# A change to a kernel

A Trainium2 kernel in raw Bass. Each change is traced through the code before it is run; then its result is given, and at the end why.

## The inputs

From the reference program:

~~~python
kernel_name = 'mk_perceiver_d2_seqx_r8_18cf1c'
~~~

The reference program's inputs, by name, type and shape:

~~~text
x: float32 [1, 64, 256]
ctx_512: float32 [1, 6272, 64]
L0_xattn_Wq: float32 [256, 256]
L0_xattn_Wkv_expand: float32 [512, 64]
L0_xattn_Wout: float32 [256, 256]
L0_attn_gamma: float32 [256]
L0_attn_beta: float32 [256]
L0_attn_W_in: float32 [1024, 256]
L0_attn_W_out: float32 [256, 512]
L0_attn_dt: float32 [512]
L0_ffn_Wg: float32 [8, 256, 256]
L0_ffn_Wu: float32 [8, 256, 256]
L0_ffn_Wd: float32 [8, 256, 256]
L0_ffn_Ga: float32 [2, 256, 64]
L0_ffn_Gb: float32 [2, 64, 256]
L0_ffn_Ua: float32 [2, 256, 64]
L0_ffn_Ub: float32 [2, 64, 256]
L0_ffn_Da: float32 [2, 256, 64]
L0_ffn_Db: float32 [2, 64, 256]
L0_ffn_Wr: float32 [256, 8]
L0_ffn_temperature: float32 [1]
L1_xattn_Wq: float32 [2048, 256]
L1_xattn_w_kc_q: float32 [16, 128, 192]
L1_xattn_w_kc_kv: float32 [16, 128, 64]
L1_xattn_W_qr: float32 [16, 192, 64]
L1_xattn_W_kr: float32 [16, 64, 64]
L1_xattn_Wo: float32 [256, 2048]
L1_attn_W_attn: float32 [256, 768]
L1_attn_b_attn: float32 [768]
L1_attn_W_proj: float32 [256, 256]
L1_attn_b_proj: float32 [256]
L1_ffn_router_w: float32 [32, 256]
L1_ffn_w_gate: float32 [32, 256, 96]
L1_ffn_w_up: float32 [32, 256, 96]
L1_ffn_w_down: float32 [32, 96, 256]
~~~

## The kernel

This version passes the check below. Parts that the changes do not touch are left out, as marked.

~~~python
from contextlib import ExitStack
import math
import numpy as np
import concourse.bass as bass
from concourse import mybir
F32 = mybir.dt.float32
F32R = mybir.dt.float32r
BF16 = mybir.dt.bfloat16
ALU = mybir.AluOpType
ACT = mybir.ActivationFunctionType
AX = mybir.AxisListType.X
P = 128
S = 64
D = 256
DC = D // P
EPS = 1e-5
FMAX = float(np.finfo(np.float32).max)
HUGE = 1e30
A_HD, A_NH = 16, 16
B_INNER = 512
C_E, C_F, C_R, C_LORA = 8, 256, 64, 2
GOLDEN_CENTER = 1.0 / math.e
GOLDEN_LOWER = 0.5 - math.log(4.0 / 3.0)
GOLDEN_UPPER = 0.5
CTX, L = 6272, 64
NT = CTX // P
X_H, X_K, X_CQ, X_R = 16, 128, 192, 64
X_HALF = X_CQ // 2
E_HD, E_NH = 8, 32
F_E, F_K, F_I = 32, 8, 96
GRP = 2
GH = X_H // GRP
GQ = GH * S
QT = GQ // P
BODY = 7
NPASS = NT // BODY
KGROUPS = -(-NT // 4)
KEYS_FIRST = 4
KEYS_HALF = 8
KEYS_LAST = 11
CHUNK = BODY * P
HALF = CHUNK // 2
HALVES = ((0, 4), (4, BODY))
F_STEPS = F_E // 4
BANK = 512
C_ID, C_ADDA, C_CAPA, C_ADDE, C_CAPE, C_PAR, C_BLKA, C_BLKE, C_ROPE, C_ONE, C_NH = (
    0, 128, 192, 256, 320, 384, 386, 394, 410, 666, 667)
C_N = 672
def constants():
# ... lines 50 to 64 left out
    sin, cos = rope(S, X_CQ)
    for n, t in enumerate((cos[:, :X_HALF], cos[:, X_HALF:], sin[:, :X_HALF], sin[:, X_HALF:])):
        c[:X_HALF, C_ROPE + n * S:C_ROPE + (n + 1) * S] = t.T
    c[:, C_ONE] = 1.0
    c[:, C_NH] = -0.5
    return c
def rope(length, dim, each=2):
    inv = (1.0 / np.float32(10000.0) ** (np.arange(0, dim, 2, dtype=np.float32) / np.float32(dim)))
    f = np.arange(length, dtype=np.float32)[:, None] * inv.astype(np.float32)[None, :]
    return (np.repeat(np.sin(f), each, axis=-1).astype(np.float32),
            np.repeat(np.cos(f), each, axis=-1).astype(np.float32))
SLOT = (0, 1, 2, 0, 1, 2, 1)
SLOT_AGE = (4, 2, 4, 3, 3, 3, 2)
SPLIT = (0, 1, 2, 3, 0, 1, 2)
SPLIT_AGE = (3, 3, 3, 7, 4, 4, 4)
C_PAIR = (1, 2, 3, 0)
QK_BANK = (5, 3, 4, 5)
QHK_BANK = (6, 7)
QBIG_BANK = ((2, 3), (3, 0))
Q_BANK = (2, 3)
FOLDS_FIRST = 5
FOLD_BANK = (1, 2)
MAX_BANK = (6, 7, 4, 5)
LOW_POOL = (3, 4)
LAG = 2
MAX_AFTER = (1, 1, 1, 1, 1, 1, 2)
NORMS = ("a", "b", "b2", "c", "d", "e", "f")
def low_parts(g, i, j):
    if g == 0 and j in LOW_POOL:
        return "probs_low_pool", i * len(LOW_POOL) + (LOW_POOL.index(j) + 1)
    each = BODY - len(LOW_POOL)
    if g == 0:
        return "probs_low", i * each + (1 + sum(k not in LOW_POOL for k in range(j)))
    return "probs_low", i * BODY + (each * NPASS + j + 1)
W = dict(start=11, xT=4, d_xT=8, a_softmax=3, a_probs=3, a_o=2, a_oT=2, b_norm=10, b_gate=4, c_norm=13,
         max=7, next_max=5, q_rope=4, d_norm=10, max_row=1, den=4, e_norm=13, e_softmax=14, e_probs=1, e_o=2, e_oT=2, f_norm=11)
LOADS = dict(x=1, cst=1, actx=2, awkv=1, awq=1, awo=1, b=3, bw=2, cgu_first=1, lora=3, cgu=1, cdown=1, ctx=1,
             rope=1, wr=2, wo=2, wq=1, kcq=1, fwr=1, ebias=2, ew=2, fgu=1, fdown=1)
def build(nc, dram, out):
    with ExitStack() as ctx:
        base = -(-nc.sbuf_base // 64) * 64
        width = (nc.sbuf_usable_end - base) // 4 - 16
        ctx.enter_context(nc.sbuf_tensor("arena", [P, width], F32))
        def at(name, col, shape, dtype=F32):
            assert col + math.prod(shape[1:]) <= width, name
            return nc.alloc_sbuf_tensor_at(name, shape, dtype, offset=base + 4 * col)
        R1 = 0
        R2 = 12288
        R3 = 20480
# ... lines 114 to 117 left out
        R8 = 42368
        R9 = 45952
        R10 = 49024
        VEC = R10 + C_N + 3 * D + 2 * P
        WORK = VEC + 512
        l0_gu = at("l0_gu", R1, [P, DC, C_E, 2 * C_F])
        l0_down = at("l0_down", R1 + 8192, [P, DC, C_E, D])
        qhk = at("qhk", R1, [P, X_H, S])
        q_lo = at("q_lo", R1 + 1024, [X_HALF, X_H, S])
        q_hi = at("q_hi", R1 + 2048, [X_HALF, X_H, S])
        q_lo_sin = at("q_lo_sin", R1 + 3072, [X_HALF, X_H, S])
        q_hi_sin = at("q_hi_sin", R1 + 4096, [X_HALF, X_H, S])
        l1_gu = at("l1_gu", R1, [P, DC, F_E // 2, 4 * F_I])
        x_wq = at("x_wq", R2, [P, DC, X_H * X_K])
        x_kcq = at("x_kcq", R2 + 4096, [P, X_H, X_CQ])
        x_kckv = at("x_kckv", R2 + 7168, [P, X_H, L])
        l1_down = at("l1_down", R2, [F_I, F_E, D])
        x_wo = at("x_wo", R3, [P, X_H, D])
        att_a = dict(kbd=at("kbd_a", R4, [P, DC, 8, S]), sc=at("sc_a", R4 + 1024, [P, 8, S]),
                     pt=at("pt_a", R4 + 1536, [P, 4, P]))
        x_qk = at("x_qk", R4, [X_HALF, 2, X_H, L])
        e_w = at("e_w", R4, [P, DC, 3 * D])
        e_wp = at("e_wp", R4 + 1536, [P, DC, D])
        turned = at("turned", R5, [P, NT, L])
        a_wq = at("a_wq", R5 + 3136, [P, DC, D])
# ... lines 143 to 157 left out
        q_hh = at("q_hh", R7 + 3328, [P, X_H * S], F32R)
        q_lm = at("q_lm", R7 + 4352, [P, X_H * S], F32R)
# ... lines 160 to 197 left out
        rope_q = cst[0:X_HALF, C_ROPE:C_ROPE + 4 * S].rearrange("p (n s) -> p n s", n=4)
        used = [0]
        def cols(w, rows=P):
            used[0] += w
            assert used[0] <= 512
            return vec[0:rows, used[0] - w:used[0]]
# ... lines 204 to 218 left out
        ps = ctx.enter_context(nc.psum_tensor("ps", [P, 8 * BANK], F32))
        def bank(b, n=BANK, start=0, rows=slice(0, P)):
            return ps[rows, b * BANK + start:b * BANK + start + n]
        sems = {}
        def ev(name):
            if name not in sems:
                sems[name] = ctx.enter_context(nc.semaphore(name))
            return sems[name]
        def loaded(eng, name):
            eng.wait_ge(ev("ld_" + name), 16 * LOADS[name])
        steps = {"dve": 0}
        def mark(ins):
            steps["dve"] += 1
            ins.then_inc(ev("dve_step"), 1)
            return steps["dve"]
        def link(eng, ins):
            eng.wait_ge(ev("dve_step"), mark(ins))
# ... lines 236 to 242 left out
        def _(sp):
            def load(name, dst, src):
                sp.dma_start(dst, src).then_inc(ev("ld_" + name), 16)
            load("x", res[:, :], dram["x"])
            load("cst", cst[:, :], dram["cst"])
# ... lines 248 to 274 left out
            load("ebias", e_bp[:, :], dram["e_bp"].partition_broadcast(S))
            sp.wait_ge(ev("q_low"), GRP)
            sp.wait_ge(ev("wo_fold_psum"), X_H // 2)
            load("ew", e_w[:, :, :], dram["e_w"])
            load("ew", e_wp[:, :, :], dram["e_wp"])
# ... lines 280 to 285 left out
        def _(pool):
            def norm_scale(t):
                pool.wait_ge(ev("variance"), 1 + NORMS.index(t))
                pool.tensor_tensor(rstd, var_eps, cst[0:S, C_NH:C_NH + 1], ALU.pow).then_inc(ev("rstd"), 1)
            loaded(pool, "cst")
            norm_scale("a")
# ... lines 292 to 298 left out
            pool.tensor_tensor(kv[:, :, :].rearrange("p t (f e) -> p t f e", e=2), pairs,
                               cos.unsqueeze(3).broadcast_to([P, NT, half, 2]), ALU.mult).then_inc(ev("rope_cos"), 1)
            for a, b in ((0, half), (half, 0)):
                pool.tensor_tensor(
# ... lines 303 to 306 left out
                if a == 0:
                    norm_scale("c")
            pool.wait_ge(ev("rope_cos"), 1)
            pool.wait_ge(ev("rope_sin"), 2)
            pool.tensor_tensor(kv[:, :, 0:half], kv[:, :, 0:half], turned[:, :, 0:half],
                               ALU.subtract).then_inc(ev("roped"), 1)
            pool.tensor_tensor(kv[:, :, half:L], kv[:, :, half:L], turned[:, :, half:L],
                               ALU.add).then_inc(ev("roped"), 1)
            norm_scale("d")
            def stage_kv(g, i, half):
                a, b = HALVES[half]
                n = i * 2 + (g * 2 * NPASS + half)
                src = kv[:, bass.ds(i * BODY + a, b - a), :] if not isinstance(i, int) else \
                    kv[:, i * BODY + a:i * BODY + b, :]
                free = i * BODY + (g * NT - (BODY - b))
                if not isinstance(free, int) or free > 0:
                    pool.wait_ge(ev("weighted"), free)
                pool.tensor_copy(st_kv[:, a:b, :], src).then_inc(ev("kv_staging"), 1)
                pool.tensor_copy(st_kvh[:, a:b, 0:L], src).then_inc(ev("kv_staging"), 1)
                pool.wait_ge(ev("kv_staging"), 2 * n + 2)
                pool.tensor_tensor(st_kvl[:, a:b, 0:L], st_kv[:, a:b, :], st_kvh[:, a:b, 0:L].bitcast(F32),
                                   ALU.subtract).then_inc(ev("kv_staged"), 1)
            pool.wait_ge(ev("b_done"), 1)
            pool.memset(st_kvh[:, :, L:L + 1].bitcast(F32), 1.0).then_inc(ev("kv_ones"), 1)
            pool.memset(st_kvl[:, :, L:L + 1].bitcast(F32), 0.0).then_inc(ev("kv_ones"), 1)
            def pool_low(i, j):
                pool.wait_ge(ev("probs"), i * BODY + (j + 1))
                pool.tensor_tensor(probs_l[:, SPLIT[j], :], probs[:, SLOT[j], :], probs_h[:, SPLIT[j], :].bitcast(F32),
                                   ALU.subtract).then_inc(ev("probs_low_pool"), 1)
            stage_kv(0, 0, 0)
            stage_kv(0, 0, 1)
            for j in LOW_POOL:
                pool_low(0, j)
            with pool.Fori(1, NPASS) as i:
                stage_kv(0, i, 0)
                stage_kv(0, i, 1)
                for j in LOW_POOL:
                    pool_low(i, j)
            for half in range(2):
                stage_kv(1, 0, half)
            with pool.Fori(1, NPASS) as i:
                for half in range(2):
                    stage_kv(1, i, half)
            norm_scale("e")
            norm_scale("f")
        @block.scalar
        def _(act):
            def softmax_exp(t):
                sc, nh = att[t]["sc"], att[t]["nh"]
                for u in range(2):
                    hs = slice(u * nh // 2, (u + 1) * nh // 2)
                    act.wait_ge(ev(t + "_shifted"), u + 1)
                    act.activation(sc[:, hs, :], sc[:, hs, :], ACT.Exp).then_inc(ev(t + "_exp"), 1)
            def probs_turned(t):
                pairs = att[t]["nh"] // 2
                for u in range(2):
                    act.wait_ge(ev(t + "_probsT_psum"), u + 1)
                    act.activation(att[t]["pt"][:, u * pairs // 2:(u + 1) * pairs // 2, :],
                                   bank(6 + u, pairs // 2 * P).rearrange("p (j q) -> p j q", j=pairs // 2),
                                   ACT.Copy).then_inc(ev(t + "_probsT"), 1)
            act.wait_ge(ev("dt_min"), 1)
            act.activation(dt_e, dt_col, ACT.Exp, bias=dt_min, scale=-1.0).then_inc(ev("dt_exp"), 1)
# ... lines 369 to 373 left out
            for n in range(4):
# ... lines 375 to 378 left out
                act.activation(x_qk[:, n // 2, 8 * (n % 2):8 * (n % 2) + 8, :],
                               bank(QK_BANK[n], rows=slice(0, X_HALF)).rearrange("p (h d) -> p h d", h=8),
                               ACT.Copy).then_inc(ev("qk_fold"), 1)
            act.wait_ge(ev("c_logits"), 1)
            act.wait_ge(ev("temp_inv"), 1)
# ... lines 384 to 390 left out
            for j in range(C_E // 2):
                if j == C_E // 2 - 1:
                    act.wait_ge(ev("lora_x_psum"), 1)
                    act.activation(lora_x[:, :, :], bank(6, 2 * S).rearrange("p (q s) -> p q s", q=2),
                                   ACT.Copy).then_inc(ev("lora_x"), 1)
                act.wait_ge(ev("c_gu"), j + 1)
                act.activation(c_mid[:, j, :], bank(2 + j, C_F), ACT.Silu).then_inc(ev("c_silu"), 1)
            def keys_high(n):
                w = min(4, NT - 4 * n) * P
                act.wait_ge(ev("keysT"), n + 1)
                act.activation(keys[0:L, n * BANK:n * BANK + w], bank(n % 2, w, rows=slice(0, L)),
                               ACT.Copy).then_inc(ev("keys_high"), 1)
            for n in range(2):
                act.wait_ge(ev("c_midT_psum"), n + 1)
                act.activation(c_midT[:, 2 * n:2 * n + 2, :, :],
                               bank(2 + n).rearrange("p (j f q) -> p j f q", j=2, f=2),
                               ACT.Copy).then_inc(ev("c_midT"), 1)
            act.wait_ge(ev("lora_m_psum"), 1)
            act.activation(lora_m[:, :], bank(7, S), ACT.Copy).then_inc(ev("lora_m"), 1)
            for n in range(KEYS_HALF - 1):
                keys_high(n)
            for n in range(2):
                act.wait_ge(ev("qhk_psum"), n + 1)
                act.activation(qhk[:, 8 * n:8 * n + 8, :], bank(QHK_BANK[n]).rearrange("p (h s) -> p h s", h=8),
                               ACT.Copy).then_inc(ev("qhk"), 1)
                if n == 0:
                    for k in range(KEYS_HALF - 1, KEYS_LAST):
                        keys_high(k)
            def queries_high(g):
                q, at_q = bank(Q_BANK[g], GQ, rows=slice(0, L)), slice(g * GQ, (g + 1) * GQ)
                act.wait_ge(ev("q_psum"), g + 1)
                act.activation(q_hh[0:L, at_q], q, ACT.Copy).then_inc(ev("q_high"), 1)
                if g:
                    act.activation(q_hh[L:2 * L, at_q], q, ACT.Copy).then_inc(ev("q_high_twice"), 1)
            queries_high(0)
            for n in range(KEYS_LAST, KGROUPS):
                keys_high(n)
            for n in range(X_H // 2):
                if n == FOLDS_FIRST:
                    queries_high(1)
                act.wait_ge(ev("wo_fold_psum"), n + 1)
                act.activation(x_wo[0:L, 2 * n:2 * n + 2, :],
                               bank(FOLD_BANK[n % 2], rows=slice(0, L)).rearrange("p (h d) -> p h d", h=2),
                               ACT.Copy).then_inc(ev("wo_fold"), 1)
            act.preload_act_table(ACT.Exp)
            for g in range(GRP):
                def exps(i):
                    for j in range(BODY):
                        t = i * BODY + (g * NT + j)
                        scores = bank(1 + SLOT[j], GQ)
                        act.wait_ge(ev("scores"), t + 1)
                        if not (isinstance(t, int) and t < SPLIT_AGE[j]):
                            act.wait_ge(ev("weighted"), t + (1 - SPLIT_AGE[j]))
                        act.activation(probs_h[:, SPLIT[j], :], scores, ACT.Exp).then_inc(ev("probs_high"), 1)
                        if not (isinstance(t, int) and t < SLOT_AGE[j]):
                            last = j - SLOT_AGE[j]
                            if last >= 0:
                                name, n = low_parts(g, i, last)
                            elif isinstance(i, int) and i == 0:
                                name, n = low_parts(g - 1, NPASS - 1, last + BODY)
                            else:
                                name, n = low_parts(g, i - 1, last + BODY)
                            act.wait_ge(ev(name), n)
                        act.activation(probs[:, SLOT[j], :], scores, ACT.Exp).then_inc(ev("probs"), 1)
# ... lines 455 to 458 left out
                act.activation(ctx_un[:, g, :], bank(4 * g, GQ, rows=slice(0, L + 1)),
                               ACT.Copy).then_inc(ev("ctx_un"), 1)
            softmax_exp("e")
            probs_turned("e")
# ... lines 463 to 473 left out
        def _(dve):
            def norm(t, src, dst):
                link(dve, dve.bn_stats(stats, src))
                link(dve, dve.bn_aggr(mean_var, stats))
                dve.tensor_scalar(var_eps, mean_var[:, 1:2], EPS, None, ALU.add).then_inc(ev("variance"), 1)
                dve.wait_ge(ev("rstd"), 1 + NORMS.index(t))
                dve.tensor_scalar(dst, src, mean_var[:, 0:1], rstd, ALU.subtract,
                                  ALU.mult).then_inc(ev("norm"), 1)
            def turned_twice(t, b=0):
                dve.wait_ge(ev(t + "_xT_psum"), 1)
                src = bank(b, 2 * S).rearrange("p (c s) -> p c s", c=DC).unsqueeze(2)
                dve.tensor_copy(xT[:, :, :, :], src.broadcast_to([P, DC, 2, S])).then_inc(ev(t + "_xT"), 1)
            def head_blocks(t):
                a = att[t]
# ... lines 488 to 507 left out
            def queries(t):
                dve.wait_ge(ev(t + "_q_psum"), 1)
                if t == "e":
                    for c in range(DC):
                        dve.tensor_scalar(qT[:, c, :], bank(3, S, c * S), e_bias[:, c:c + 1], att[t]["scale"],
                                          ALU.add, ALU.mult).then_inc(ev(t + "_q"), 1)
                else:
                    dve.tensor_scalar(qT, bank(3, DC * S).rearrange("p (c s) -> p c s", c=DC), att[t]["scale"], None,
                                      ALU.mult).then_inc(ev(t + "_q"), 1)
            def softmax(t):
                a = att[t]
                nh, sc, hd = a["nh"], a["sc"], a["hd"]
                half = nh // 2
                def each(v, hs):
                    return v[:, hs].unsqueeze(2).broadcast_to([P, half, S])
                halves = (slice(0, half), slice(half, nh))
# ... lines 524 to 527 left out
                for u, hs in enumerate(halves):
                    dve.wait_ge(ev("dve_step"), capped[u])
                    link(dve, dve.tensor_reduce(row_max[:, hs], sc[:, hs, :], AX, ALU.max))
                    dve.tensor_tensor(sc[:, hs, :], sc[:, hs, :], each(row_max, hs),
                                      ALU.subtract).then_inc(ev(t + "_shifted"), 1)
                for u, hs in enumerate(halves):
                    dve.wait_ge(ev(t + "_exp"), u + 1)
# ... lines 535 to 543 left out
            def add_halves(done, count, b, last):
                dve.wait_ge(ev(done), count)
                link(dve, dve.tensor_tensor(res[:, :], bank(b, D, rows=slice(0, S)), res[:, :], ALU.add))
                ins = dve.tensor_tensor(res[:, :], bank(b, D, rows=slice(S, 2 * S)), res[:, :], ALU.add)
                if last:
                    ins.then_inc(ev("result"), 1)
                else:
                    link(dve, ins)
# ... lines 552 to 567 left out
            norm("b", res[:, :], nrm[:, :])
            dve.wait_ge(ev("norm"), 1 + NORMS.index("b"))
            norm("b2", nrm[:, :], nrm2[:, :])
            link(dve, dve.tensor_tensor(res[:, :], res[:, :], nrm[:, :], ALU.add))
            dve.wait_ge(ev("b_xT_psum"), 1)
            for c in range(DC):
                dve.tensor_scalar(xT[:, c, 0, :], bank(0, S, c * S), gamma[:, c:c + 1], beta[:, c:c + 1],
                                  ALU.mult, ALU.add).then_inc(ev("b_xT"), 1)
            proj = bank(1, 8 * S).rearrange("p (c s) -> p c s", c=8)
            dve.wait_ge(ev("b_proj"), 1)
            dve.tensor_scalar(b_clip[:, :, :], proj, -15.0, 15.0, ALU.max, ALU.min).then_inc(ev("b_clipped"), 1)
            link(dve, dve.tensor_tensor(b_z[:, :, :], proj[:, 0:4, :],
                                        dt_w.unsqueeze(2).broadcast_to([P, 4, S]), ALU.mult))
# ... lines 581 to 593 left out
            link(dve, dve.tensor_scalar(dist, inh, GOLDEN_CENTER, None, ALU.subtract))
            dve.scalar_tensor_tensor(dist, dist, -1.0, dist, ALU.mult, ALU.max).then_inc(ev("c_dist"), 1)
            dve.wait_ge(ev("c_zone"), 1)
            link(dve, dve.scalar_tensor_tensor(zone, inh, GOLDEN_UPPER, zone, ALU.is_le, ALU.mult))
# ... lines 598 to 610 left out
            link(dve, dve.tensor_scalar(no_expert, no_expert, -1.0, 1.0, ALU.mult, ALU.add))
            link(dve, dve.scalar_tensor_tensor(w_zone, w_zone, no_expert, left[:, 0:C_E], ALU.mult, ALU.add,
                                               accum_out=w_sum))
            link(dve, dve.tensor_scalar(w_sum, w_sum, 1e-8, None, ALU.max))
            link(dve, dve.reciprocal(w_sum, w_sum))
            for half in range(2):
# ... lines 617 to 619 left out
                dve.wait_ge(ev("c_silu"), j + 1)
                dve.scalar_tensor_tensor(c_mid[:, j, :], c_mid[:, j, :], w_c[:, C_PAIR[j]:C_PAIR[j] + 1], bank(2 + j, C_F, C_F),
                                         ALU.mult, ALU.mult).then_inc(ev("c_mid"), 1)
            def keys_low(n):
                w = min(4, NT - 4 * n) * P
                dve.wait_ge(ev("keys_high"), n + 1)
                dve.tensor_tensor(keys[L:2 * L, n * BANK:n * BANK + w], bank(n % 2, w, rows=slice(0, L)),
                                  keys[0:L, n * BANK:n * BANK + w].bitcast(F32),
                                  ALU.subtract).then_inc(ev("keys_low"), 1)
            for n in range(2):
                keys_low(n)
            add_halves("c_sum", 1, 4, False)
            def rotate(n):
                hs = slice(8 * n, 8 * n + 8)
                def tab(k):
                    return rope_q[:, k, :].unsqueeze(1).broadcast_to([X_HALF, 8, S])
                lo, hi = (bank(b, rows=slice(0, X_HALF)).rearrange("p (h s) -> p h s", h=8) for b in QBIG_BANK[n])
                dve.wait_ge(ev("qbig_psum"), n + 1)
                dve.tensor_tensor(q_lo[:, hs, :], lo, tab(0), ALU.mult).then_inc(ev("q_rot"), 1)
                dve.tensor_tensor(q_hi[:, hs, :], hi, tab(1), ALU.mult).then_inc(ev("q_rot"), 1)
                dve.tensor_tensor(q_hi_sin[:, hs, :], hi, tab(2), ALU.mult).then_inc(ev("q_rot"), 1)
                dve.tensor_tensor(q_lo_sin[:, hs, :], lo, tab(3), ALU.mult).then_inc(ev("q_rot"), 1)
                dve.wait_ge(ev("q_rot"), 4 * (n + 1))
                dve.tensor_tensor(q_lo[:, hs, :], q_lo[:, hs, :], q_hi_sin[:, hs, :],
                                  ALU.subtract).then_inc(ev("q_roped"), 1)
                dve.tensor_tensor(q_hi[:, hs, :], q_hi[:, hs, :], q_lo_sin[:, hs, :],
                                  ALU.add).then_inc(ev("q_roped"), 1)
            norm("d", res[:, :], nrm[:, :])
            turned_twice("d", 5)
            for n in range(2, KEYS_HALF + 1):
                keys_low(n)
            dve.memset(st_h1[L:L + 2, :].bitcast(F32), 1.0).then_inc(ev("st_ones"), 1)
            rotate(0)
            for n in range(KEYS_HALF + 1, KGROUPS):
                if n == KEYS_LAST:
                    dve.wait_ge(ev("q_high"), 1)
                    dve.tensor_copy(q_hh[L:2 * L, 0:GQ], q_hh[0:L, 0:GQ].bitcast(F32)).then_inc(ev("q_high_twice"), 1)
                keys_low(n)
            def queries_low(g):
                at_q = slice(g * GQ, (g + 1) * GQ)
                dve.wait_ge(ev("q_high"), g + 1)
                dve.tensor_tensor(q_lm[0:L, at_q], bank(Q_BANK[g], GQ, rows=slice(0, L)),
                                  q_hh[0:L, at_q].bitcast(F32), ALU.subtract).then_inc(ev("q_low"), 1)
            def stage(g, i, half):
                a, b = HALVES[half]
                src = bass.ds(i * CHUNK + a * P, (b - a) * P) if not isinstance(i, int) else \
                    slice(i * CHUNK + a * P, i * CHUNK + b * P)
                free = i * BODY + (g * NT - (BODY - b))
                if not isinstance(free, int) or free > 0:
                    dve.wait_ge(ev("scores"), free)
                dve.tensor_copy(st_hl[:, a * P:b * P], keys[:, src].bitcast(F32)).then_inc(ev("staged"), 1)
                dve.tensor_copy(st_h1[0:L, a * P:b * P], keys[0:L, src].bitcast(F32)).then_inc(ev("staged"), 1)
            def maximum(g, i, m):
                n = i * 2 * QT + (g * 2 * QT * NPASS + m)
                j, k = m // 2, m % 2
                dst = key_max[:, j, bass.ds(i * 2 + k, 1)] if not isinstance(i, int) else \
                    key_max[:, j, 2 * i + k:2 * i + k + 1]
                dve.wait_ge(ev("max_scores"), n + 1)
                dve.tensor_reduce(dst, bank(MAX_BANK[m % 4], HALF), AX, ALU.max).then_inc(ev("key_max"), 1)
            def low(g, i, j):
                if g == 0 and j in LOW_POOL:
                    return
                t = i * BODY + (g * NT + j)
                dve.wait_ge(ev("probs"), t + 1)
                dve.tensor_tensor(probs_l[:, SPLIT[j], :], probs[:, SLOT[j], :],
                                  probs_h[:, SPLIT[j], :].bitcast(F32), ALU.subtract).then_inc(ev("probs_low"), 1)
            def shift(g):
                dve.wait_ge(ev("key_max"), (g + 1) * 2 * QT * NPASS)
                link(dve, dve.tensor_reduce(q_max[:, :], key_max[:, :, :], AX, ALU.max))
                link(dve, dve.tensor_copy(q_max_split[:, :, 0], q_max[:, :]))
                dve.tensor_tensor(q_max_split[:, :, 1], q_max[:, :], q_max_split[:, :, 0].bitcast(F32),
                                  ALU.subtract).then_inc(ev("q_max"), 1)
                dve.wait_ge(ev("q_max_row"), g + 1)
                dve.tensor_scalar(q_lm[L:L + 2, g * GQ:(g + 1) * GQ], bank(5, GQ, rows=slice(L, L + 2)), -1.0,
                                  None, ALU.mult).then_inc(ev("q_shift"), 1)
            def invert_sums(g):
                dve.wait_ge(ev("den_psum"), g + 1)
                if g:
                    dve.wait_ge(ev("den_row"), g)
                dve.reciprocal(den_inv[:, 0:QT], bank(5, QT)).then_inc(ev("den_inv"), 1)
            def weigh(g):
                dve.wait_ge(ev("den_row"), g + 1)
                dve.tensor_tensor(ctx_n[:, g, :], bank(6, GQ, rows=slice(0, L)), ctx_un[0:L, g, :],
                                  ALU.mult).then_inc(ev("ctx_n"), 1)
            for m in range(4):
                maximum(0, 0, m)
            queries_low(0)
            rotate(1)
            for m in range(4, 4 * QT):
                maximum(0, m // (2 * QT), m % (2 * QT))
            queries_low(1)
            with dve.Fori(2, NPASS) as i:
                for m in range(2 * QT):
                    maximum(0, i, m)
            stage(0, 0, 0)
            shift(0)
            for g in range(GRP):
                def turn(i):
                    m = 0
                    for j in range(BODY):
                        if j == 1:
                            stage(g, i, 1)
                        if j == 5:
                            if not (isinstance(i, int) and i == NPASS - 1):
                                stage(g, i + 1, 0)
                            elif g + 1 < GRP:
                                stage(g + 1, 0, 0)
                        low(g, i, j)
                        if g + 1 < GRP:
                            for _ in range(MAX_AFTER[j]):
                                maximum(g + 1, i, m)
                                m += 1
                        if g and isinstance(i, int) and i == 0:
                            if j == 3:
                                invert_sums(g - 1)
                            if j == 4:
                                weigh(g - 1)
# ... lines 737 to 781 left out
        def _(pe):
            def keep_warm(n, b):
                for _ in range(n):
                    pe.matmul(bank(b), warm_data[:, :], warm_data[:, :].unsqueeze(1).broadcast_to([P, BANK // P, P]),
                              start=True, stop=True)
            def turn_x(t, src, norm, b=0, warm=(0, 7)):
                pe.wait_ge(ev("norm"), 1 + NORMS.index(norm))
                for c in range(DC):
                    ins = pe.transpose(bank(b, S, c * S), src[:, c * P:(c + 1) * P], ident[0:S, 0:S])
                ins.then_inc(ev(t + "_xT_psum"), 1)
                keep_warm(*warm)
            def mask_scores(t):
                add = cst[:, att[t]["add"]:att[t]["add"] + S].unsqueeze(1).broadcast_to([P, BANK // S, S])
                for k in range(att[t]["nh"] * S // BANK):
                    pe.matmul(bank(4 + k), ident, add, start=True, stop=False)
            def small_attention(t):
                a = att[t]
                nh, hd, pt = a["nh"], a["hd"], a["pt"]
                pairs = nh // 2
                pe.wait_ge(ev(t + "_q"), DC if t == "e" else 1)
                for c in range(DC):
                    pe.wait_ge(ev(t + "_kbd"), c + 1)
# ... lines 804 to 837 left out
            def fold_keys(n):
                half, hh = n // 2, n % 2
                r = slice(hh * S, hh * S + S)
                loaded(pe, "wr")
                for h in range(8):
                    ins = pe.matmul(bank(QK_BANK[n], L, h * L, rows=slice(0, X_HALF)),
                                    x_wqr[r, h, half * X_HALF:(half + 1) * X_HALF], x_wkr[r, h, :],
                                    start=True, stop=True)
                ins.then_inc(ev("qk_fold_psum"), 1)
# ... lines 847 to 919 left out
            def turn_keys(n):
                if n >= 2:
                    pe.wait_ge(ev("keys_low"), n - 1)
                for t in range(4 * n, min(4 * n + 4, NT)):
                    ins = pe.transpose(bank(n % 2, P, (t % 4) * P, rows=slice(0, L)), kv[:, t, :], ident)
                ins.then_inc(ev("keysT"), 1)
# ... lines 926 to 955 left out
            for n in range(2, KEYS_FIRST):
                turn_keys(n)
                if n == 3:
                    keep_warm(W["d_norm"], 6)
            turn_x("d", nrm, "d", 5, warm=(W["d_xT"], 7))
            loaded(pe, "wq")
            pe.wait_ge(ev("d_xT"), 1)
            def first_queries(g, keys):
                for h in range(GH):
                    for d in range(DC):
                        col = (g * GH + h) * X_K
                        ins = pe.matmul(bank(QHK_BANK[g], S, h * S), x_wq[:, d, col:col + X_K], xT[:, d, 0, :],
                                        start=(d == 0), stop=(d == DC - 1))
                    if h == GH - 1:
                        ins.then_inc(ev("qhk_psum"), 1)
                    if h % 2 and keys + h // 2 < (KEYS_LAST if g else KEYS_HALF):
                        turn_keys(keys + h // 2)
            def wide_queries(g):
                pe.wait_ge(ev("qhk"), g + 1)
                for h in range(GH):
                    for half in range(2):
                        ins = pe.matmul(bank(QBIG_BANK[g][half], S, h * S, rows=slice(0, X_HALF)),
                                        x_kcq[:, g * GH + h, half * X_HALF:(half + 1) * X_HALF],
                                        qhk[:, g * GH + h, :], start=True, stop=True)
                ins.then_inc(ev("qbig_psum"), 1)
            def last_queries(g):
                pe.wait_ge(ev("q_roped"), 2 * (g + 1))
                for h in range(g * GH, (g + 1) * GH):
                    for half, q in ((0, q_lo), (1, q_hi)):
                        ins = pe.matmul(bank(Q_BANK[g], S, (h % GH) * S, rows=slice(0, L)), x_qk[:, half, h, :],
                                        q[:, h, :], start=(half == 0), stop=(half == 1))
                ins.then_inc(ev("q_psum"), 1)
            first_queries(0, KEYS_FIRST)
            turn_keys(KEYS_HALF)
            loaded(pe, "kcq")
            wide_queries(0)
            first_queries(1, KEYS_HALF + 1)
            last_queries(0)
            for n in range(KEYS_LAST, KGROUPS):
                turn_keys(n)
            pe.wait_ge(ev("qhk"), 2)
            def max_scores(g, i, m):
                n = i * 2 * QT + (g * 2 * QT * NPASS + m)
                j, k = m // 2, m % 2
                if not isinstance(n, int) or n >= 4:
                    pe.wait_ge(ev("key_max"), n - 3)
                src = bass.ds(i * CHUNK + k * HALF, HALF) if not isinstance(i, int) else \
                    slice(i * CHUNK + k * HALF, i * CHUNK + (k + 1) * HALF)
                pe.matmul(bank(MAX_BANK[m % 4], HALF), q_hh[:, g * GQ + j * P:g * GQ + (j + 1) * P], keys[:, src],
                          start=True, stop=True).then_inc(ev("max_scores"), 1)
            def max_row(g):
                pe.wait_ge(ev("q_max"), g + 1)
                for j in range(QT):
                    ins = pe.matmul(bank(5, P, j * P, rows=slice(L, L + 2)), q_max_split[:, j, :].bitcast(F32), ident,
                                    start=True, stop=True)
                ins.then_inc(ev("q_max_row"), 1)
            def sums(g):
                pe.wait_ge(ev("ctx_un"), g + 1)
                for n in range(QT):
                    ins = pe.matmul(bank(5, 1, n), ctx_un[L:L + 1, g, n * P:(n + 1) * P],
                                    cst[L:L + 1, C_ONE:C_ONE + 1], start=True, stop=True)
                ins.then_inc(ev("den_psum"), 1)
            def sums_row(g):
                pe.wait_ge(ev("den_inv"), g + 1)
                for j in range(QT):
                    ins = pe.matmul(bank(6, P, j * P, rows=slice(0, L)), den_inv[:, j:j + 1].broadcast_to([P, L]), ident,
                                    start=True, stop=True)
                ins.then_inc(ev("den_row"), 1)
            def output(g):
                pe.wait_ge(ev("ctx_n"), g + 1)
                for h in range(GH):
                    r = slice((h % 2) * S, (h % 2) * S + S)
                    ins = pe.matmul(bank(7, D, rows=r), ctx_n[:, g, h * S:(h + 1) * S], x_wo[0:L, g * GH + h, :],
                                    start=(g == 0 and h < 2), stop=(g == GRP - 1 and h >= GH - 2))
                ins.then_inc(ev("d_sum"), 1)
            def fold_output(n):
                if n >= 2:
                    pe.wait_ge(ev("wo_fold"), n - 1)
                for h in range(2):
                    ins = pe.matmul(bank(FOLD_BANK[n % 2], D, h * D, rows=slice(0, L)), x_kckv[:, 2 * n + h, :],
                                    x_wo[:, 2 * n + h, :], start=True, stop=True)
                ins.then_inc(ev("wo_fold_psum"), 1)
            pe.wait_ge(ev("q_high"), 1)
            pe.wait_ge(ev("q_high_twice"), 1)
            for m in range(4):
                max_scores(0, 0, m)
            pe.wait_ge(ev("keys_low"), KGROUPS)
            wide_queries(1)
            loaded(pe, "wo")
            pe.wait_ge(ev("q_low"), 1)
            for k in range(FOLDS_FIRST):
                fold_output(k)
                if 4 + k < 2 * QT:
                    max_scores(0, 0, 4 + k)
            for m in range(2):
                max_scores(0, 1, m)
            last_queries(1)
            for m in range(2, 4):
                max_scores(0, 1, m)
            for k in range(FOLDS_FIRST, X_H // 2):
                max_scores(0, 1, k - 1)
                fold_output(k)
            max_scores(0, 1, 2 * QT - 1)
            with pe.Fori(2, NPASS) as i:
                for m in range(2 * QT):
                    max_scores(0, i, m)
            pe.wait_ge(ev("wo_fold"), X_H // 2)
            pe.wait_ge(ev("q_low"), GRP)
            keep_warm(W["max"], 1)
            max_row(0)
            keep_warm(W["max_row"], 1)
            for g in range(GRP):
                at_q = slice(g * GQ, (g + 1) * GQ)
                def weight(t, i, j, first, last):
                    acc, p_h, p_l = bank(4 * g, GQ, rows=slice(0, L + 1)), probs_h[:, SPLIT[j], :], probs_l[:, SPLIT[j], :]
                    pe.wait_ge(ev("probs_high"), t + 1)
                    pe.matmul(acc, st_kvh[:, j, :], p_h, start=first, stop=False)
                    pe.matmul(acc, st_kvl[:, j, :], p_h, start=False, stop=False)
                    name, n = low_parts(g, i, j)
                    pe.wait_ge(ev(name), n)
                    pe.matmul(acc, st_kvh[:, j, :], p_l, start=False, stop=last).then_inc(ev("weighted"), 1)
                def scores_begin(i, j):
                    t = i * BODY + (g * NT + j)
                    if j in (0, 4):
                        pe.wait_ge(ev("staged"), i * 4 + (g * 4 * NPASS + (2 if j == 0 else 4)))
                    if not (isinstance(t, int) and t < SLOT_AGE[j]):
                        pe.wait_ge(ev("probs"), t + (1 - SLOT_AGE[j]))
                    pe.matmul(bank(1 + SLOT[j], GQ), st_hl[:, j * P:(j + 1) * P], q_hh[:, at_q], start=True, stop=False)
                def passes(i):
                    first = isinstance(i, int) and i == 0
                    m = 0
                    for j in range(BODY):
# ... lines 1088 to 1092 left out
                        if not (first and j < LAG):
                            if (j - LAG) % BODY in (0, 4):
                                pe.wait_ge(ev("kv_staged"), i * 2 + (g * 2 * NPASS + (1 if j == LAG else 2)))
                            weight(t - LAG, i if j >= LAG else i - 1, (j - LAG) % BODY, first and j == LAG, False)
                        if g + 1 < GRP:
# ... lines 1098 to 1118 left out
                if g + 1 < GRP:
                    pe.wait_ge(ev("key_max"), (g + 2) * 2 * QT * NPASS - 3)
                    keep_warm(W["next_max"], 6)
                    max_row(g + 1)
# ... lines 1123 to 1153 left out
            def gate_up(u):
                if u >= 2:
                    pe.wait_ge(ev("f_mid"), 2 * u - 2)
                for d in range(DC):
                    for e in range(2):
                        ins = pe.matmul(bank(2 + u % 2, 4 * F_I, rows=slice(e * S, e * S + S)), xT[:, d, 0, :],
                                        l1_gu[:, d, 2 * u + e, :], start=(d == 0), stop=(d == DC - 1))
                ins.then_inc(ev("f_gu"), 1)
            def turn_mid(u):
                if u >= 2:
                    pe.wait_ge(ev("f_midT"), u - 1)
                for j in range(2):
                    pe.wait_ge(ev("f_mid"), 2 * u + j + 1)
                    ins = pe.transpose(bank(6 + u % 2, P, j * P, rows=slice(0, F_I)), f_mid[:, u % 2, j, :], ident)
                ins.then_inc(ev("f_midT_psum"), 1)
            def down(u):
                pe.wait_ge(ev("f_midT"), u + 1)
                for j in range(2):
                    for e in range(2):
                        ins = pe.matmul(bank(0, D, rows=slice(e * S, e * S + S)), f_midT[:, u % 2, j, e * S:e * S + S],
                                        l1_down[:, 4 * u + 2 * j + e, :], start=(u + j == 0),
                                        stop=(u == F_STEPS - 1 and j == 1))
                ins.then_inc(ev("f_down"), 1)
# ... lines 1177 to 1184 left out
def kernel(**inputs):
# ... lines 1186 to 1188 left out
    def rows(w):
        return w.reshape((w.shape[0] // P, P) + w.shape[1:]).swapaxes(0, 1)
    def halves(w):
        n = w.shape[0] // 2
        return w.reshape(2, n, *w.shape[1:]).transpose(0, 2, 1, 3).reshape(2 * w.shape[1], n, w.shape[2])
# ... lines 1194 to 1235 left out
    dram = {k: nc.dram_tensor(k, v.shape, F32, kind="ExternalInput").ap() for k, v in data.items()}
    out = nc.dram_tensor("out", (S, D), F32, kind="ExternalOutput").ap()
# ... lines 1238 to 1241 left out
~~~

## The check

Each version is built for the chip and then run in the instruction-level simulator with its race detector on. The run must end, and the outputs must be finite and agree with the reference within bounds. A version can fail by a data race, a semaphore race, a deadlock, NaN or inf, wrong values, a read of memory that it has not written, or a refusal by the build. The simulator fills memory that was never written with NaN and refuses most reads of bytes that still belong to an earlier tile. The race detector takes semaphore waits and drains, with what follows from them, as order. Queue order serves between TensorE's matmuls and transposes, except in the row-tile case below; on another engine it does not order a compute instruction's write after an earlier compute instruction's read, whatever the distance. It also counts as data races, when nothing orders them, two engines on one PSUM bank and 32-partition quadrant, reads included; two matmuls from different row tiles of one tiling mode into one bank and quadrant; and two Pool instructions in which different Q7 cores both read or both write the same 16 partitions, the cores being counted from each operand's start partition. A wait on an engine's compute instruction covers its earlier compute instructions. Most reads of SBUF or PSUM bytes last written under another tensor's name are refused, padding included.

## Change 1, to the kernel above

~~~diff
--- before.py
+++ after.py
@@ -82,7 +82,6 @@
 QHK_BANK = (6, 7)
 QBIG_BANK = ((2, 3), (3, 0))
 Q_BANK = (2, 3)
-FOLDS_FIRST = 5
 FOLD_BANK = (1, 2)
 MAX_BANK = (6, 7, 4, 5)
 LOW_POOL = (3, 4)
@@ -97,7 +96,7 @@
         return "probs_low", i * each + (1 + sum(k not in LOW_POOL for k in range(j)))
     return "probs_low", i * BODY + (each * NPASS + j + 1)
 W = dict(start=11, xT=4, d_xT=8, a_softmax=3, a_probs=3, a_o=2, a_oT=2, b_norm=10, b_gate=4, c_norm=13,
-         max=7, next_max=5, q_rope=4, d_norm=10, max_row=1, den=4, e_norm=13, e_softmax=14, e_probs=1, e_o=2, e_oT=2, f_norm=11)
+         max=6, next_max=5, q_rope=4, d_norm=10, max_row=1, den=4, e_norm=13, e_softmax=14, e_probs=1, e_o=2, e_oT=2, f_norm=11)
 LOADS = dict(x=1, cst=1, actx=2, awkv=1, awq=1, awo=1, b=3, bw=2, cgu_first=1, lora=3, cgu=1, cdown=1, ctx=1,
              rope=1, wr=2, wo=2, wq=1, kcq=1, fwr=1, ebias=2, ew=2, fgu=1, fdown=1)
 def build(nc, dram, out):
@@ -127,6 +126,7 @@
         q_hi = at("q_hi", R1 + 2048, [X_HALF, X_H, S])
         q_lo_sin = at("q_lo_sin", R1 + 3072, [X_HALF, X_H, S])
         q_hi_sin = at("q_hi_sin", R1 + 4096, [X_HALF, X_H, S])
+        q_wide = at("q_wide", R1 + 5120, [X_HALF, 2, GH, S])
         l1_gu = at("l1_gu", R1, [P, DC, F_E // 2, 4 * F_I])
         x_wq = at("x_wq", R2, [P, DC, X_H * X_K])
         x_kcq = at("x_kcq", R2 + 4096, [P, X_H, X_CQ])
@@ -335,6 +335,17 @@
                                    ALU.subtract).then_inc(ev("probs_low_pool"), 1)
             stage_kv(0, 0, 0)
             stage_kv(0, 0, 1)
+            hs = slice(GH, 2 * GH)
+            pool.wait_ge(ev("q_wide"), 2)
+            for dst, half, k in ((q_lo, 0, 0), (q_hi_sin, 1, 2), (q_hi, 1, 1), (q_lo_sin, 0, 3)):
+                pool.tensor_tensor(dst[:, hs, :], q_wide[:, half, :, :],
+                                   rope_q[:, k, :].unsqueeze(1).broadcast_to([X_HALF, GH, S]),
+                                   ALU.mult).then_inc(ev("q_rot_pool"), 1)
+            pool.wait_ge(ev("q_rot_pool"), 4)
+            pool.tensor_tensor(q_lo[:, hs, :], q_lo[:, hs, :], q_hi_sin[:, hs, :],
+                               ALU.subtract).then_inc(ev("q_roped"), 1)
+            pool.tensor_tensor(q_hi[:, hs, :], q_hi[:, hs, :], q_lo_sin[:, hs, :],
+                               ALU.add).then_inc(ev("q_roped"), 1)
             for j in LOW_POOL:
                 pool_low(0, j)
             with pool.Fori(1, NPASS) as i:
@@ -425,13 +436,17 @@
             queries_high(0)
             for n in range(KEYS_LAST, KGROUPS):
                 keys_high(n)
+            act.wait_ge(ev("qbig_psum"), 2)
+            for half in range(2):
+                act.activation(q_wide[:, half, :, :],
+                               bank(QBIG_BANK[1][half], rows=slice(0, X_HALF)).rearrange("p (h s) -> p h s", h=GH),
+                               ACT.Copy).then_inc(ev("q_wide"), 1)
             for n in range(X_H // 2):
-                if n == FOLDS_FIRST:
-                    queries_high(1)
                 act.wait_ge(ev("wo_fold_psum"), n + 1)
                 act.activation(x_wo[0:L, 2 * n:2 * n + 2, :],
                                bank(FOLD_BANK[n % 2], rows=slice(0, L)).rearrange("p (h d) -> p h d", h=2),
                                ACT.Copy).then_inc(ev("wo_fold"), 1)
+            queries_high(1)
             act.preload_act_table(ACT.Exp)
             for g in range(GRP):
                 def exps(i):
@@ -629,17 +644,17 @@
             for n in range(2):
                 keys_low(n)
             add_halves("c_sum", 1, 4, False)
-            def rotate(n):
-                hs = slice(8 * n, 8 * n + 8)
+            def rotate():
+                hs = slice(0, GH)
                 def tab(k):
-                    return rope_q[:, k, :].unsqueeze(1).broadcast_to([X_HALF, 8, S])
-                lo, hi = (bank(b, rows=slice(0, X_HALF)).rearrange("p (h s) -> p h s", h=8) for b in QBIG_BANK[n])
-                dve.wait_ge(ev("qbig_psum"), n + 1)
+                    return rope_q[:, k, :].unsqueeze(1).broadcast_to([X_HALF, GH, S])
+                lo, hi = (bank(b, rows=slice(0, X_HALF)).rearrange("p (h s) -> p h s", h=GH) for b in QBIG_BANK[0])
+                dve.wait_ge(ev("qbig_psum"), 1)
                 dve.tensor_tensor(q_lo[:, hs, :], lo, tab(0), ALU.mult).then_inc(ev("q_rot"), 1)
                 dve.tensor_tensor(q_hi[:, hs, :], hi, tab(1), ALU.mult).then_inc(ev("q_rot"), 1)
                 dve.tensor_tensor(q_hi_sin[:, hs, :], hi, tab(2), ALU.mult).then_inc(ev("q_rot"), 1)
                 dve.tensor_tensor(q_lo_sin[:, hs, :], lo, tab(3), ALU.mult).then_inc(ev("q_rot"), 1)
-                dve.wait_ge(ev("q_rot"), 4 * (n + 1))
+                dve.wait_ge(ev("q_rot"), 4)
                 dve.tensor_tensor(q_lo[:, hs, :], q_lo[:, hs, :], q_hi_sin[:, hs, :],
                                   ALU.subtract).then_inc(ev("q_roped"), 1)
                 dve.tensor_tensor(q_hi[:, hs, :], q_hi[:, hs, :], q_lo_sin[:, hs, :],
@@ -649,7 +664,7 @@
             for n in range(2, KEYS_HALF + 1):
                 keys_low(n)
             dve.memset(st_h1[L:L + 2, :].bitcast(F32), 1.0).then_inc(ev("st_ones"), 1)
-            rotate(0)
+            rotate()
             for n in range(KEYS_HALF + 1, KGROUPS):
                 if n == KEYS_LAST:
                     dve.wait_ge(ev("q_high"), 1)
@@ -689,6 +704,8 @@
                 link(dve, dve.tensor_copy(q_max_split[:, :, 0], q_max[:, :]))
                 dve.tensor_tensor(q_max_split[:, :, 1], q_max[:, :], q_max_split[:, :, 0].bitcast(F32),
                                   ALU.subtract).then_inc(ev("q_max"), 1)
+                if g == 0:
+                    stage(0, 0, 0)
                 dve.wait_ge(ev("q_max_row"), g + 1)
                 dve.tensor_scalar(q_lm[L:L + 2, g * GQ:(g + 1) * GQ], bank(5, GQ, rows=slice(L, L + 2)), -1.0,
                                   None, ALU.mult).then_inc(ev("q_shift"), 1)
@@ -704,14 +721,12 @@
             for m in range(4):
                 maximum(0, 0, m)
             queries_low(0)
-            rotate(1)
             for m in range(4, 4 * QT):
                 maximum(0, m // (2 * QT), m % (2 * QT))
             queries_low(1)
             with dve.Fori(2, NPASS) as i:
                 for m in range(2 * QT):
                     maximum(0, i, m)
-            stage(0, 0, 0)
             shift(0)
             for g in range(GRP):
                 def turn(i):
@@ -1043,19 +1058,12 @@
             wide_queries(1)
             loaded(pe, "wo")
             pe.wait_ge(ev("q_low"), 1)
-            for k in range(FOLDS_FIRST):
+            for k in range(X_H // 2):
                 fold_output(k)
-                if 4 + k < 2 * QT:
-                    max_scores(0, 0, 4 + k)
-            for m in range(2):
+                max_scores(0, 0, 4 + k) if 4 + k < 2 * QT else max_scores(0, 1, 4 + k - 2 * QT)
+            for m in range(4, 2 * QT):
                 max_scores(0, 1, m)
             last_queries(1)
-            for m in range(2, 4):
-                max_scores(0, 1, m)
-            for k in range(FOLDS_FIRST, X_H // 2):
-                max_scores(0, 1, k - 1)
-                fold_output(k)
-            max_scores(0, 1, 2 * QT - 1)
             with pe.Fori(2, NPASS) as i:
                 for m in range(2 * QT):
                     max_scores(0, i, m)
~~~

### Trace

1. The diff, in order.
   - `FOLDS_FIRST` is deleted and `W["max"]` goes from 7 to 6.
   - New SBUF name `q_wide` at R1+5120, shape [96, 2, 8, 64], 1024 columns.
   - Pool: after the two `stage_kv(0, 0, *)` calls, it waits `q_wide` 2, does four products into heads 8..15 (`q_rot_pool`), then two combines (`q_roped`).
   - ACT: waits `qbig_psum` 2, copies banks 3 and 0 to `q_wide`, runs all eight folds, then `queries_high(1)`.
   - DVE: `rotate()` handles heads 0..7 only; `rotate(1)` is removed; `stage(0, 0, 0)` moves into `shift(0)`.
   - PE: all eight folds are interleaved with max scores, then the rest of pass 1, then `last_queries(1)`.

2. `q_wide` space. It covers R1+5120 to R1+6144, after `q_hi_sin`, which ends at R1+5120, and below R2 = R1+12288. It overlies `l0_gu` (8192 columns). ACT writes it only after `qbig_psum` 2, which PE signals after its layer-c matmuls. ACT writes [96, 8, 64] for half 0 and half 1, and Pool reads exactly those bytes under the same name. `l1_gu` overlies it later. The visible SP queue waits `q_low` 2, which follows `q_psum` 2, hence `q_roped` 4, hence all Pool reads. The `fgu` load itself is in left-out lines, so its place is not guessed.

3. Legality on Pool. The Trainium skill says GpSimd cannot access PSUM. The Pool operands are `q_wide`, `rope_q` and the `q_*` tiles, all SBUF and F32, all starting at partition 0 with 96 rows, so each Q7 core works on its own partitions. The combines wait `q_rot_pool` 4, which completes all four products. The pairs are lo·tab0 − hi·tab2 and hi·tab1 + lo·tab3, matching DVE's `rotate()`. The values agree.

4. Can `q_roped` be met by the wrong increments? Two engines now raise it: DVE to 2, Pool to 4. Pool starts after `q_wide` 2, which follows `qbig_psum` 2. PE reaches `wide_queries(1)` only after `last_queries(0)` waited `q_roped` 2. DVE's two increments therefore precede both of Pool's, and the thresholds 2 and 4 are unambiguous.

5. Deadlock. PE at k=0..3 issues `fold_output(k)` and `max_scores(0,0,4..7)`; at k=4..7 it issues `max_scores(0,1,0..3)`; then m=4..7 of pass 1. Those are n=4..15 in order, the same order DVE consumes. Fold k waits `wo_fold` k−1; ACT reaches the folds after `qbig_psum` 2, already issued. `last_queries(1)` waits `q_roped` 4 from Pool, whose earlier first stages have no `weighted` wait (free = −3 and 0). ACT then gets `q_psum` 2, and DVE gets `q_high` 2. No cycle appears.

6. Banks of the wide queries. ACT reads banks 3 and 0. The next write to bank 3 is `last_queries(1)`, behind `q_roped` 4, hence after ACT's copies. Fold banks are 1 and 2; bank 2 was read by `queries_high(0)` and `queries_low(0)`, and PE waits `q_low` 1 before fold 0. Bank 0 is next used as the accumulator, much later. These close.

7. The moved `stage(0, 0, 0)` still raises `staged` to 2 before the turns, and PE's first wait is `staged` 2. In `shift(0)` it sits after `q_max`, so `max_row(0)` does not depend on it. It closes.

8. Moved `queries_high(1)`. It holds two activations, both reading bank 3, rows 0..63:
   `act.activation(q_hh[0:L, at_q], q, ACT.Copy).then_inc(ev("q_high"), 1)` and, for g=1, `act.activation(q_hh[L:2 * L, at_q], q, ACT.Copy).then_inc(ev("q_high_twice"), 1)`.
   DVE's `queries_low(1)` waits `q_high` 2 and then reads `bank(Q_BANK[1], GQ, rows=slice(0, L))`: bank 3, rows 0..63 again. The wait covers the first activation only. Does anything order the second one against the DVE read?

9. Before the change a chain did. `queries_high(1)` came ahead of fold n=5 on ACT. PE's `fold_output(7)` waited `wo_fold` 6, raised by fold n=5, which covers both earlier activations. `max_scores(0, 1, 7)` came after that, and DVE's `maximum` number 15 waited `max_scores` 16 just before `queries_low(1)`. So the DVE read followed the second activation.

10. After the change. On ACT all `wo_fold` increments precede `queries_high(1)`, so no `wo_fold` wait covers it. On PE `max_scores(0, 1, 7)` is issued before `last_queries(1)`, so `max_scores` 16 says nothing about it either. DVE between its 16th maximum and `queries_low(1)` waits only `q_high` 2. In the other direction, the second activation has no wait of its own: ACT goes from `q_high` straight to it, with nothing from DVE. With `q_psum` 2 met, ACT finishes its first copy, starts the second, and DVE starts its subtraction on the same bank and quadrants 0 and 1. The Trainium skill states that ScalarE and VectorE reading one bank and quadrant at once is a collision, reads included. The check counts the same pair as a data race. Nothing closes it.

11. Other uses of `q_high_twice`. The only printed wait is for 1, while PE's `wo_fold` 8 wait used to cover the upper half of `q_hh` for g=1. It no longer does, and `q_low` 2 carries only `q_high` 2. The score matmul for t=2 writes bank 3 (SLOT 2), and its printed wait is skipped since 2 < SLOT_AGE[2] = 4. This may be a second unordered pair with the same activation; `passes` is partly left out, so it is not rested on.

12. Weighing. Ring counts, the new buffer, Pool legality, the split `q_roped` and the interleaving all hold. The pair in step 10 is unordered whatever the timing: ACT's second read of bank 3 against DVE's `queries_low(1)` read. No earlier failure appears. The forecast is that the race detector reports a PSUM bank conflict on bank 3.

Verdict before the run: it fails with a data race (chance of passing: 4 in 100).

### Result

The version failed with a data race.

~~~text
PsumBankConflict: PSUM bank conflict (core 0): DVE READ(ps) and the earlier Activation READ(ps) both use PSUM bank 3, partitions 0-31, and nothing orders them: the earlier instruction is Activation instruction #50 and engine DVE is only synchronized with Activation instructions through #49.
Prior Instruction I-433 : ACT Activation out=[dt.float32r@q_hh_87_set+66048:[[1024, 64], [1, 512]]] in=[dt.float32@ps_set+1536:[[4096, 64], [1, 512]], 0, 1, 0] func=ActivationFunctionType.Copy  update:S[q_high_twice]++1
Current Instruction I-942 : DVE TensorTensor wait:S[q_high]>=2 out=[dt.float32r@q_lm_88_set+512:[[1024, 64], [1, 512]]] in=[dt.float32@ps_set+1536:[[4096, 64], [1, 512]], dt.float32@q_hh_87_set+512:[[1024, 64], [1, 512]]] op=AluOpType.subtract  update:S[q_low]++1
Prior Instruction Traceback:
  File 
~~~

## Trying a fix

Step 10 found it: Activation #50 is the `q_high_twice` copy, while DVE's I-942 waits only `q_high` 2, raised by #49. `queries_low(1)` must wait `q_high_twice` 2; PE's `q_low` 2 wait then also closes step 11's open uses.

~~~diff
--- before.py
+++ after.py
@@ -674,4 +674,6 @@
                 at_q = slice(g * GQ, (g + 1) * GQ)
                 dve.wait_ge(ev("q_high"), g + 1)
+                if g:
+                    dve.wait_ge(ev("q_high_twice"), g + 1)
                 dve.tensor_tensor(q_lm[0:L, at_q], bank(Q_BANK[g], GQ, rows=slice(0, L)),
                                   q_hh[0:L, at_q].bitcast(F32), ALU.subtract).then_inc(ev("q_low"), 1)
~~~

DVE's own copy supplies count 1 and the second activation of `queries_high(1)` supplies count 2, so the bank 3 reads become ordered. That activation needs nothing from `queries_low(1)`, so no cycle arises. PE's earlier wait for count 1 precedes `last_queries(1)` and hence the second increment, so the semaphore stays unambiguous. What remains is a fault in left-out lines that the first one hid, which seems unlikely. Chance of passing: 90 in 100.

The patched version passed the check.

The pass bears out the cause: with the second activation ordered before `queries_low(1)`, no further fault shows; the patched version was not run on a chip. The patch cures the fault. It gives up only the overlap of DVE's subtraction with that activation, which is the collision itself. For `g` = 1 the retained `q_high` wait is redundant, since a wait on an engine's compute instruction covers its earlier compute instructions.

## Why change 1 failed

The deciding rule is that two engines may not use one PSUM bank and quadrant unordered, reads included. It stands in the check and on the Trainium skill's PSUM page, where a ScalarE read beside a VectorE read raised the collision and mostly returned wrong data, so a chip is exposed too when the reads overlap. Before the change, the `wo_fold` and `max_scores` chain of step 9 protected these lines.

The trace in hindsight. Steps 9 and 10 decided it, and they hold: the old order rested on waits for later instructions, and the change moved `queries_high(1)` behind every fold on ACT and `last_queries(1)` behind `max_scores(0, 1, 7)` on PE.

Step 2 left the place of the `fgu` load open, and the pass shows no fault there. Step 11 left its pair open because `passes` is partly left out. In the patched version printed lines close it: DVE raises `q_low` 2 only after `q_high_twice` 2, and PE waits `q_low` 2 before `max_row(0)` and the score matmuls. The failing run could not settle that doubt, since it stopped at the first conflict.

To carry over. When a change moves a block that reads a PSUM bank more than once, check that each other engine's use of the same bank and quadrant is ordered against every one of those reads, so that a wait meant to follow the block covers its last read, and list which waits on later instructions used to cover it by their place in the order.
